# Hybrid SSD, latent attention and routed-expert tower with codebook weights

A Trainium2 kernel in raw Bass, and a series of changes to it. Each change is traced through the code, then its result is given.

The kernel runs a token tower over 16 sequences of 128 tokens: per-vocabulary tables, a state-space layer, a feed-forward layer with weights decoded from a 16-entry codebook, attention, a top-4 router over 64 experts with 64 slots each, and a weighted combine. Five instruction streams (SP, Pool, TensorE, ScalarE, VectorE) run hardware loops that mostly handle two items per trip, with two slots in many SBUF buffers, indexed by `p` or `q`. PSUM banks pass between TensorE and the readers through `act_full`/`act_free` and `dve_full`/`dve_free`. Every other hand-over is an explicit semaphore count: compute instructions add 1 and DMAs add 16. `barrier(e, k)` separates the phases by draining each engine and waiting until all five have added to `phase_end`.

## The inputs

The reference program's inputs, by name, type and shape:

~~~text
x: int32 [16, 128]
L0_tok_emb_table: float32 [128, 512]
L0_tok_norm_weight: float32 [512]
L0_tok_proj_weight: float32 [512, 512]
L0_attn_A_log: float32 [32]
L0_attn_D: float32 [32]
L0_attn_B_w: float32 [64, 512]
L0_attn_B_b: float32 [64]
L0_attn_C_w: float32 [64, 512]
L0_attn_C_b: float32 [64]
L0_attn_dt_w: float32 [32, 512]
L0_attn_dt_b: float32 [32]
L0_attn_out_w: float32 [512, 512]
L0_attn_out_b: float32 [512]
L0_ffn_lut: float32 [16]
L0_ffn_gate_idx: int32 [1376, 512]
L0_ffn_up_idx: int32 [1376, 512]
L0_ffn_down_idx: int32 [512, 1376]
L1_attn_Wcq: float32 [512, 192]
L1_attn_g_q: float32 [192]
L1_attn_Wdq: float32 [192, 512]
L1_attn_Wdqr: float32 [192, 1024]
L1_attn_Wckv: float32 [512, 128]
L1_attn_g_kv: float32 [128]
L1_attn_Wdk: float32 [128, 512]
L1_attn_Wdv: float32 [128, 512]
L1_attn_Wkr: float32 [512, 64]
L1_attn_Wo: float32 [512, 512]
L1_ffn_router_w: float32 [64, 512]
L1_ffn_router_bias: float32 [64]
L1_ffn_gate_w: float32 [64, 128, 512]
L1_ffn_up_w: float32 [64, 128, 512]
L1_ffn_down_w: float32 [64, 512, 128]
L1_ffn_sh_gate_w: float32 [2, 512, 512]
L1_ffn_sh_up_w: float32 [2, 512, 512]
L1_ffn_sh_down_w: float32 [2, 512, 512]
~~~

## The kernel

This version passes the check below. Parts that the changes do not touch are left out, as marked.

~~~python
from contextlib import ExitStack
import concourse.bass as bass
from concourse import mybir
F32 = mybir.dt.float32
I32 = mybir.dt.int32
U32 = mybir.dt.uint32
ALU = mybir.AluOpType
ACT = mybir.ActivationFunctionType
AX = mybir.AxisListType
P = 128
B = 16
D = 512
KD = D // P
V = 128
H0, HP, N0, CH = 32, 16, 64, 64
INTER = 1376
NF = 11
H1, HD, RD = 16, 32, 64
HQ = HD + RD
QL, KVL = 192, 128
E, TOPK, F, CAP = 64, 4, 128, 64
SHF = 1024
EPS_RMS, EPS_LN = 1e-6, 1e-5
CREDIT = 4
LUTN = 520
LUT_COLS = 2 * KD * INTER + NF * D
NCHUNK = LUT_COLS // LUTN
G4 = 4
C_ID, C_GT, C_LE, C_STR, C_ONE, C_TRI, C_IOTA, C_COS, C_SIN, C_P = 0, 128, 256, 384, 512, 640, 704, 768, 832, 896
C_N = 897
class Steps:
    def __init__(self, sem, base=0):
        self.sem, self.base, self.k = sem, base, 0
    def up(self, ins):
        ins.then_inc(self.sem, 1)
        self.k += 1
        return self.base + self.k
    def now(self):
        return self.base + self.k
class Ring:
    def __init__(self, banks, base=0):
        self.banks, self.base, self.k = banks, base, 0
    def take(self):
        n, bank = self.base + self.k, self.banks[self.k % len(self.banks)]
        self.k += 1
        return n, bank
def wait(e, idle, sem, value):
    e.wait_ge(sem, value)
    if not isinstance(value, int):
        e.sem_inc(idle, 1)
def tower(nc, a, out, stop=None):
    with ExitStack() as ctx:
        def sem(name):
            return ctx.enter_context(nc.semaphore(name))
        def sbuf(scope, name, shape, dt=F32):
            return scope.enter_context(nc.sbuf_tensor(name, shape, dt))
# ... lines 57 to 63 left out
        mhalf = sbuf(ctx, "mhalf", [P, 1])
        wslot = sbuf(ctx, "wslot", [P, B, TOPK])
        gslot = sbuf(ctx, "gslot", [P, B, TOPK], I32)
        ident = cst[:, C_ID:C_ID + P]
        psum = ctx.enter_context(nc.psum_tensor("psum", [P, 8, 512], F32))
# ... lines 69 to 161 left out
        topi = sbuf(sr, "topi", [P, 2, 8], U32)
        topf = sbuf(sr, "topf", [P, 2, TOPK])
        hot = sbuf(sr, "hot", [P, 2, TOPK, E])
        hw = sbuf(sr, "hw", [P, 2, TOPK, E])
        msk = sbuf(sr, "msk", [P, 2, E])
        cum = sbuf(sr, "cum", [P, 3, E])
        tk = sbuf(sr, "tk", [P, 2, 8, TOPK])
        tsum = sbuf(sr, "tsum", [P, 2, 2])
        islot = sbuf(sr, "islot", [P, 2, TOPK], I32)
        zrow = sbuf(sr, "zrow", [P, D])
        sr.close()
# ... lines 173 to 180 left out
        sc = ExitStack()
        yk = sbuf(sc, "yk", [P, 2, TOPK, D])
        cix = sbuf(sc, "cix", [P, 2, TOPK], I32)
        cw = sbuf(sc, "cw", [P, 2, TOPK])
        ac = sbuf(sc, "ac", [P, 2, D])
        sc.close()
        d_h = nc.dram_tensor("tab_h", [V, D], F32).ap()
        d_x = nc.dram_tensor("tab_x", [V, D], F32).ap()
        d_s = nc.dram_tensor("tab_s", [V, P], F32).ap()
        d_xg = nc.dram_tensor("slots_x", [E * CAP, D], F32).ap()
        d_y = nc.dram_tensor("slots_y", [E * CAP, D], F32).ap()
        act_full, act_free = sem("act_full"), sem("act_free")
        dve_full, dve_free = sem("dve_full"), sem("dve_free")
        idle = {k: sem(f"idle_{k}") for k in ("pe", "act", "dve", "pool", "sp")}
        dve_step, act_step, pool_step = sem("dve_step"), sem("act_step"), sem("pool_step")
        phase_end = sem("phase_end")
        ld_a, ld_b, ld_c, ld_d, ld_r = (sem(f"ld_{x}") for x in "abcdr")
        var_ready, rstd_ready = sem("var_ready"), sem("rstd_ready")
        ms_ready = sem("ms_ready")
        x_ready = sem("x_ready")
        hraw_ready, dtin_ready, sp_ready, tab_ready, tab_stored = (
            sem(x) for x in ("hraw_ready", "dtin_ready", "sp_ready", "tab_ready", "tab_stored"))
        small_in, hot_ready, mhalf_ready = sem("small_in"), sem("hot_ready"), sem("mhalf_ready")
        cs_ready = sem("cs_ready")
        xh_used = sem("xh_used")
        segr_ready = sem("segr_ready")
        g_ready, xd_ready, y_ready = sem("g_ready"), sem("xd_ready"), sem("y_ready")
        bst_ready = sem("bst_ready")
        l_ready = sem("l_ready")
        qi_ld, xh_ld, we_ld, xe_ld, yk_ld = (
            [sem(f"{x}_{p}") for p in range(2)] for x in ("qi_in", "xh_in", "we_in", "xe_in", "yk_in"))
        qi_used, qm_ready, qt_ready, qt_used, qw_ready, qw_stored = (
            sem(x) for x in ("qi_used", "qm_ready", "qt_ready", "qt_used", "qw_ready", "qw_stored"))
        sg_ready, hT_ready, hT_used, down_full, down_free = (
            sem(x) for x in ("sg_ready", "hT_ready", "hT_used", "down_full", "down_free"))
        lat_ready, rope_ready, mx_ready, o_ready = (sem(x) for x in ("lat_ready", "rope_ready", "mx_ready", "o_ready"))
        nlm_ready, ex_ready, msk_ready, slot_ready, scattered, xg_zero = (
            sem(x) for x in ("nlm_ready", "ex_ready", "msk_ready", "slot_ready", "scattered", "xg_zero"))
        we_used, he_ready, ye_ready, ye_out, sge_ready = (
            sem(x) for x in ("we_used", "he_ready", "ye_ready", "ye_out", "sge_ready"))
        cix_ready, ac_ready, ac_out = (
            sem(x) for x in ("cix_ready", "ac_ready", "ac_out"))
        NLD_A = 13
        def bank(n):
            return psum[:, n, :]
        A_AB, V_AB = [0, 1, 2, 3], [4, 5, 6, 7]
        def barrier(e, k):
            e.drain().then_inc(phase_end, 1)
            e.wait_ge(phase_end, 5 * k)
        block = ctx.enter_context(nc.Block())
        A_B, V_B = 4, 4
        A_BN, V_BN = 8, 4
        A_C, V_C = A_B + B * A_BN, V_B + B * V_BN
        A_CN, V_CN = 3 + NF, 1 + NF
        A_D, V_D = A_C + 4 * A_CN, V_C + 4 * V_CN
        A_DN, V_DN = 20, 8
        A_R, V_R = A_D + B * A_DN, V_D + B * V_DN
        A_RN, V_RN = 1, 2
        A_S, V_S = A_R + B * A_RN, V_R + B * V_RN
        NSH = SHF // P
        A_SN, V_SN = 4 + NSH, NSH
        A_E, V_E = A_S + 4 * A_SN, V_S + 4 * V_SN
        NPAIR = E // 2
        @block.sync
        def _(e):
            W = lambda s, v: wait(e, idle["sp"], s, v)
            for dst, src in ((cst[:], a["consts"]), (emb[:], a["emb"]), (projT[:], a["projT"]),
                             (nw[:], a["nw"].partition_broadcast(P)), (outb[:], a["outb"].partition_broadcast(P)),
                             (bcdtT[:], a["bcdtT"]), (bcb[:], a["bcb"].partition_broadcast(P)),
                             (alog[:], a["alog"].partition_broadcast(P)),
                             (dskip[:], a["dskip"].partition_broadcast(P)),
                             (lutb[:], a["lut"].partition_broadcast(P)), (tokix[:], a["tokix"]),
                             (xtok[:], a["xtok"].partition_broadcast(P)), (owT[:], a["owT"])):
                e.dma_start(dst, src).then_inc(ld_a, 16)
            e.wait_ge(tab_ready, 3)
            e.dma_start(d_h, htabb[:]).then_inc(tab_stored, 16)
            e.dma_start(d_x, xtab[:]).then_inc(tab_stored, 16)
            e.dma_start(d_s, stab[:]).then_inc(tab_stored, 16)
            barrier(e, 1)
            with e.Fori(0, B // 2) as j:
                for c in range(4):
                    n = j * 4 + c
                    off_in, off_out = e.snap(n * LUTN), e.snap((n - 1) * LUTN) if c else None
                    W(qi_used, n + 1)
                    e.dma_start(qi[:, c % 2, :], a["lutidx"][:, bass.ds(off_in, LUTN)]).then_inc(qi_ld[c % 2], 16)
                    if c:
                        W(qw_ready, n)
                        e.dma_start(wreg[:, bass.ds(off_out, LUTN)], qt[:, 0, :]).then_inc(qw_stored, 16)
                n = j * 4 + 3
                off_out = e.snap(n * LUTN)
                W(qw_ready, n + 1)
                e.dma_start(wreg[:, bass.ds(off_out, LUTN)], qt[:, 0, :]).then_inc(qw_stored, 16)
            e.wait_ge(qw_stored, 16 * NCHUNK)
            barrier(e, 2)
            if stop == "B":
                pass
            else:
                for dst, src in ((wq3[:], a["wq3"]), (wdq[:, 0, :], a["wdq"][0:P]), (wdq[0:QL - P, 1, :], a["wdq"][P:QL]),
                                 (wdkv[:], a["wdkv"]), (wo[:], a["wo"]),
                                 (gqb[:], a["gq"].partition_broadcast(P)), (gkb[:], a["gkv"].partition_broadcast(P))):
                    e.dma_start(dst, src).then_inc(ld_d, 16)
                barrier(e, 3)
            if stop not in ("B", "C"):
                e.dma_start(wreg[:, 0:3 * NSH * D], a["shw"]).then_inc(ld_c, 16)
                barrier(e, 4)
            if stop not in ("B", "C", "D"):
                e.dma_start(rwT[:], a["rwT"]).then_inc(ld_r, 16)
                e.dma_start(rb[:], a["rb"].partition_broadcast(P)).then_inc(ld_r, 16)
                e.wait_ge(xg_zero, 1)
                for n in range(E * CAP // P):
                    e.dma_start(d_xg[n * P:(n + 1) * P, :], zrow[:]).then_inc(xg_zero, 16)
                e.wait_ge(xg_zero, 1 + 16 * (E * CAP // P))
                barrier(e, 5)
                barrier(e, 6)
                with e.Fori(0, NPAIR // 2) as j:
                    offs = [(e.snap((2 * j + q) * 2 * P), e.snap((2 * j + q) * P)) for q in range(2)]
                    for q in range(2):
                        n = 2 * j + q
                        W(we_used, n + 1)
                        e.dma_start(wE[:, q, :, :], a["wexp"][bass.ds(offs[q][0], 2 * P), :]
                                    .rearrange("(e p) n -> p e n", p=P)).then_inc(we_ld[q], 16)
                        e.dma_start(xgE[:, q, :], d_xg[bass.ds(offs[q][1], P), :]).then_inc(xe_ld[q], 16)
                    for q in range(2):
                        n = 2 * j + q
                        W(ye_ready, n + 1)
                        e.dma_start(d_y[bass.ds(offs[q][1], P), :], yE[:, q, :]).then_inc(ye_out, 16)
                e.wait_ge(ye_out, 16 * NPAIR)
                barrier(e, 7)
                out_v = out.rearrange("b t d -> (b t) d")
                with e.Fori(0, B // 2) as j:
                    offs = [e.snap((2 * j + q) * P) for q in range(2)]
                    for q in range(2):
                        W(ac_ready, 2 * j + q + 1)
                        e.dma_start(out_v[bass.ds(offs[q], P), :], ac[:, q, :]).then_inc(ac_out, 16)
                e.wait_ge(ac_out, 16 * B)
            else:
                e.dma_start(out.rearrange("b t d -> t b d"), hres[:]).then_inc(ac_out, 16)
                e.wait_ge(ac_out, 16)
        @block.gpsimd
        def _(e):
            W = lambda s, v: wait(e, idle["pool"], s, v)
            st = Steps(pool_step)
            nr = [0]
            def rsqrt(src, k, scale, eps, src_sem, src_val):
                W(src_sem, src_val)
                st.up(e.tensor_scalar(veps[:, k:k + 1], src, scale, eps, ALU.mult, ALU.add))
                W(pool_step, st.now())
                e.tensor_tensor(rstd[:, k:k + 1], veps[:, k:k + 1], mhalf[:], ALU.pow).then_inc(rstd_ready, 1)
            def gather(dst, tab, ix, s):
                e.indirect_dma_start(dst, None, tab, bass.IndirectOffsetOnAxis(ap=ix, axis=0)).then_inc(s, 16)
            e.memset(mhalf[:], -0.5).then_inc(mhalf_ready, 1)
            e.wait_ge(mhalf_ready, 1)
            rsqrt(ssq[:, 0:1], 0, 1.0 / D, EPS_RMS, ms_ready, 1)
            rsqrt(ssq[:, 1:2], 1, 1.0 / D, EPS_RMS, ms_ready, 2)
            rsqrt(mv[:, 0, 1:2], 2, 1.0, EPS_LN, var_ready, 1)
            e.wait_ge(ld_a, 16 * NLD_A)
            e.wait_ge(tab_stored, 48)
            for i in range(B):
                gather(small[:, i, :], d_s, tokix[:, i:i + 1], small_in)
            e.wait_ge(small_in, 16 * B)
            barrier(e, 1)
            with e.Fori(0, B // 2) as j:
                s = Steps(pool_step, j * 2 + 3)
                for p in range(2):
                    i = 2 * j + p
                    W(xh_used, 2 * i + 1)
                    ix = e.snap(i)
                    s.up(e.tensor_copy(ixb[:, p:p + 1], tokix[:, bass.ds(ix, 1)]))
                    W(pool_step, s.now())
                    gather(xg[:, p, :], d_x, ixb[:, p:p + 1], xh_ld[p])
                    gather(hg[:, p, :], d_h, ixb[:, p:p + 1], xh_ld[p])
                for q in range(2):
                    for p in range(2):
# ... lines 354 to 367 left out
            def ln_pairs(base, seen, n_pairs):
                with e.Fori(0, n_pairs) as j:
                    s = Steps(pool_step, j * 2 + base)
                    for p in range(2):
                        W(var_ready, seen + 1 + 2 * j + p)
                        s.up(e.tensor_scalar(veps[:, p:p + 1], mv[:, p, 1:2], 1.0, EPS_LN, ALU.mult, ALU.add))
                        W(pool_step, s.now())
                        e.tensor_tensor(rstd[:, p:p + 1], veps[:, p:p + 1], mhalf[:], ALU.pow).then_inc(rstd_ready, 1)
# ... lines 376 to 398 left out
            with e.Fori(0, B // 2) as j:
# ... lines 400 to 405 left out
                for p in range(2):
                    W(slot_ready, 2 * j + p + 1)
                    for k in range(TOPK):
                        e.indirect_dma_start(d_xg, bass.IndirectOffsetOnAxis(ap=islot[:, p, k:k + 1], axis=0),
                                             xn[:, p, :], None, bounds_check=E * CAP - 1,
                                             oob_is_err=False).then_inc(scattered, 16)
            base += B
            e.wait_ge(scattered, 16 * TOPK * B)
            barrier(e, 5)
            ln_pairs(base, 1 + 3 * B, B // 2)
# ... lines 416 to 418 left out
            with e.Fori(0, B // 2) as j:
                for p in range(2):
                    W(cix_ready, 2 * j + p + 1)
                    for k in range(TOPK):
                        gather(yk[:, p, k, :], d_y, cix[:, p, k:k + 1], yk_ld[p])
        @block.tensor
        def _(e):
            W = lambda s, v: wait(e, idle["pe"], s, v)
            def fill(ring, free, depth):
                n, b = ring.take()
                W(free, n - depth + 1 + CREDIT)
                return n, psum[:, b, :]
            def turn(dst, src, w=P):
                return e.transpose(dst, src, ident[0:w, 0:w])
# ... lines 433 to 557 left out
            def base_h(groups_before, nf):
                return groups_before * NF
# ... lines 560 to 682 left out
            barrier(e, 6)
            with e.Fori(0, NPAIR // 2) as j:
                ra, rv = Ring([0, 1, 2, 3], A_E + j * 4), Ring([4, 5, 6, 7], V_E + j * 4)
                got = {}
# ... lines 687 to 711 left out
            barrier(e, 7)
        @block.scalar
        def _(e):
            W = lambda s, v: wait(e, idle["act"], s, v)
            def drawn(ring):
                n, b = ring.take()
                W(act_full, n + 1)
                return psum[:, b, :]
            def give(ins):
                ins.then_inc(act_free, 1)
            def copy(dst, src):
                return e.activation(dst, src, ACT.Copy)
            e.sem_inc(act_free, CREDIT)
            e.wait_ge(ld_a, 16 * NLD_A)
            ra = Ring(A_AB)
            e.activation(junk[:], emb[:], ACT.Square, accum_out=ssq[:, 0:1]).then_inc(ms_ready, 1)
            give(copy(eT[:].rearrange("p a b -> p (a b)"), drawn(ra)))
            e.wait_ge(hraw_ready, 1)
            e.wait_ge(ms_ready, 1)
            e.activation(junk[:], hraw[:], ACT.Square, accum_out=ssq[:, 1:2]).then_inc(ms_ready, 1)
            give(copy(xtT[:].rearrange("p a b -> p (a b)"), drawn(ra)))
            e.wait_ge(dtin_ready, 1)
            e.activation(sp4[:, 1, :], sp4[:, 0, :], ACT.Exp).then_inc(act_step, 1)
            e.wait_ge(act_step, 1)
            e.activation(sp4[:, 2, :], sp4[:, 1, :], ACT.Ln, bias=1.0).then_inc(sp_ready, 1)
            e.activation(alog[:], alog[:], ACT.Exp).then_inc(sp_ready, 1)
            for dst in (ecs, dec):
                give(e.activation(dst[:].rearrange("p a b -> p (a b)"), drawn(ra), ACT.Exp))
            barrier(e, 1)
            with e.Fori(0, B // 2) as j:
                ra = Ring(A_AB, A_B + j * 2 * A_BN)
                done = 0
                def look(c):
                    n = 4 * j + c
                    W(qm_ready, n + 1)
                    W(qw_stored, 16 * n)
                    for t in range(8):
                        if t == 1:
                            W(qt_used, n + 1)
                        e.activation(qt[:, t, :], qm[:, 0, :], ACT.Identity, scale=lutd[:, t:t + 1],
                                     bias=lutb[:, 2 * t:2 * t + 1]).then_inc(qt_ready, 1)
                for p in range(2):
                    give(copy(bt[:, p, :], drawn(ra)[0:N0, 0:P]))
                    give(copy(ct[:, p, :], drawn(ra)[0:N0, 0:P]))
                    copy(bst[:, p, :], small[0:CH, bass.ds(e.snap(2 * j + p), 1), 0:N0].rearrange("p a n -> p (a n)")).then_inc(bst_ready, 1)
                look(0)
                for q in range(2):
                    for p in range(2):
                        for hh in range(2):
                            ps = drawn(ra)
                            h = 16 * q + 8 * hh
                            e.activation(lg[:, p, h:h + 8, :].rearrange("p a b -> p (a b)"), ps, ACT.Exp).then_inc(act_free, 1)
                    look(1 + q)
                for p in range(2):
                    give(copy(stt[:, p, :], drawn(ra)[0:N0, :]))
                look(3)
                for p in range(2):
                    give(copy(xdt[:, p, :], drawn(ra)))
            barrier(e, 2)
            if stop == "B":
                return
            def ffn(base_a, na, nf, rows, groups_before, act_t):
                with e.Fori(0, 4) as g:
                    ra = Ring([0, 1], base_a + g * na)
                    for q in range(act_t):
                        give(copy(xT[:, :, q * P:(q + 1) * P], drawn(ra).rearrange("p (a b) -> p a b", a=KD)))
                    for f in range(nf):
                        m = rows(f)
                        ps = drawn(ra)
                        if f >= 2:
                            W(hT_ready, groups_before * NF + g * nf + f - 1)
                        e.activation(sg[0:m, f % 2, :], ps[0:m, :], ACT.Silu).then_inc(act_free, 1)
# ... lines 784 to 787 left out
            SC = float(HQ) ** -0.5
# ... lines 789 to 833 left out
            barrier(e, 5)
            ffn(A_S, A_SN, NSH, lambda f: P, 4, 4)
            barrier(e, 6)
            with e.Fori(0, NPAIR // 2) as j:
                ra = Ring([0, 1, 2, 3], A_E + j * 4)
                for q in range(2):
                    give(copy(xgT[:, q, :, :].rearrange("p a b -> p (a b)"), drawn(ra)))
                for q in range(2):
                    ps = drawn(ra)
                    e.activation(sgE[:, q, :], ps[:, 0:P], ACT.Silu).then_inc(act_free, 1)
            barrier(e, 7)
        @block.vector
        def _(e):
            W = lambda s, v: wait(e, idle["dve"], s, v)
            tt, ts, stt_ = e.tensor_tensor, e.tensor_scalar, e.scalar_tensor_tensor
            st = Steps(dve_step)
            def link(ins):
                v = st.up(ins)
                W(dve_step, v)
            def drawn(ring):
                n, b = ring.take()
                W(dve_full, n + 1)
                return psum[:, b, :]
            def give(ins):
                ins.then_inc(dve_free, 1)
            def spread(x, h, w):
                return x.unsqueeze(2).to_broadcast([x.shape[0], h, w])
            def stats(src, k):
                link(e.bn_stats(stat[:, k, 0:6], src))
                e.bn_aggr(mv[:, k, :], stat[:, k, 0:6]).then_inc(var_ready, 1)
            e.sem_inc(dve_free, CREDIT)
            e.sem_inc(down_free, CREDIT)
            e.sem_inc(qi_used, 2)
            e.sem_inc(qt_used, 1)
            e.sem_inc(xh_used, 3)
            e.wait_ge(ld_a, 16 * NLD_A)
            rv = Ring(V_AB)
            e.wait_ge(rstd_ready, 1)
            stt_(e1[:], emb[:], rstd[:, 0:1], nw[:], ALU.mult, ALU.mult).then_inc(x_ready, 1)
            tt(lutd[:], lutb[:].rearrange("p (a b) -> p a b", b=2)[:, :, 1], lutb[:].rearrange("p (a b) -> p a b", b=2)[:, :, 0],
               ALU.subtract)
            ts(onehot[:], xtok[:], cst[:, C_P:C_P + 1], None, ALU.is_equal).then_inc(hot_ready, 1)
            ps = drawn(rv)
            t = e.tensor_copy(hraw[:], ps)
            t.then_inc(hraw_ready, 1)
            e.wait_ge(hraw_ready, 1)
            e.sem_inc(dve_free, 1)
            e.wait_ge(rstd_ready, 2)
            link(ts(htab[:], hraw[:], rstd[:, 1:2], None, ALU.mult))
            tt(htabb[:], htab[:], outb[:], ALU.add).then_inc(tab_ready, 1)
            stats(htab[:], 0)
            e.wait_ge(var_ready, 1)
            e.wait_ge(rstd_ready, 3)
            t = ts(xtab[:], htab[:], mv[:, 0, 0:1], rstd[:, 2:3], ALU.subtract, ALU.mult)
            t.then_inc(x_ready, 1)
            e.wait_ge(x_ready, 2)
            ps = drawn(rv)
            link(tt(bc[:], ps[:, 0:160], bcb[:], ALU.add))
            e.sem_inc(dve_free, 1)
            link(ts(sp4[:, 3, :], bc[:, 128:160], -1.0, None, ALU.mult))
            tt(sp4[:, 0, :], sp4[:, 3, :], bc[:, 128:160], ALU.min).then_inc(dtin_ready, 1)
            e.tensor_copy(stab[:, 0:64], bc[:, 0:64])
            e.wait_ge(sp_ready, 2)
            link(stt_(stab[:, 64:96], bc[:, 128:160], 0.0, sp4[:, 2, :], ALU.max, ALU.add))
            link(stt_(stab[:, 96:128], stab[:, 64:96], -1.0, alog[:], ALU.mult, ALU.mult))
            e.drain().then_inc(tab_ready, 2)
            e.sem_inc(dve_free, 2)
            e.sem_inc(dve_full, 2)
            barrier(e, 1)
            base = st.now()
            stc = [st]
            def link(ins):
                v = stc[0].up(ins)
                W(dve_step, v)
            BPER = SSD_LINKS
# ... lines 909 to 911 left out
                def masks(c):
                    n = 4 * j + c
                    W(qi_ld[c % 2], 32 * j + 16 * (c // 2) + 16)
                    for b in (3, 2, 1, 0):
                        t = ts(qm[:, b, :], qi[:, c % 2, :], 1 << b, None, ALU.bitwise_and)
                    link(t)
                    e.sem_inc(qm_ready, 1)
                    e.sem_inc(qi_used, 1)
                def pick(c):
                    n = 4 * j + c
                    W(qt_ready, 8 * n + 8)
                    for lv, w in ((1, 1), (2, 2), (3, 4)):
                        for t in range(0, 8, 2 * w):
                            x = e.copy_predicated(qt[:, t, :], qm[:, lv, :], qt[:, t + w, :])
                        link(x)
                    e.sem_inc(qw_ready, 1)
                    e.sem_inc(qt_used, 1)
# ... lines 929 to 978 left out
            def norm(ii, q, seen_v, seen_r, seen_full, out_sem):
                pass
# ... lines 981 to 1026 left out
            HR = RD // 2
            with e.Fori(0, B // 2) as j:
                stc[0] = Steps(dve_step, base + j * D_PERIOD)
                rv = Ring(V_AB, V_D + j * 2 * V_DN)
                RB = 3 + B
# ... lines 1032 to 1078 left out
                        ts(nmx[:, p, 4 * g:4 * g + 4], mx[:, p, 4 * g:4 * g + 4], -float(HQ) ** -0.5, None, ALU.mult).then_inc(mx_ready, 1)
                for p in range(2):
                    W(act_free, A_D + j * 2 * A_DN + at[3] + p + 1 + CREDIT)
                    link(e.reciprocal(ri[:, p, :], rs[:, p, :]))
                    ps = drawn(rv)
                    link(tt(ob[:, p, :].rearrange("p (h w) -> p h w", w=HD), ps.rearrange("p (h w) -> p h w", w=HD),
                            spread(ri[:, p, :], H1, HD), ALU.mult))
                    e.sem_inc(dve_free, 1)
                    e.sem_inc(o_ready, 1)
                for p in range(2):
                    ii = e.snap(2 * j + p)
                    hrow = hres[:, bass.ds(ii, 1), :].rearrange("p a d -> p (a d)")
                    ps = drawn(rv)
                    link(tt(hrow, ps, hrow, ALU.add))
                    e.sem_inc(dve_free, 1)
                assert stc[0].k == D_PERIOD, stc[0].k
            base += B // 2 * D_PERIOD
            barrier(e, 4)
            if stop == "D":
                return
            e.wait_ge(ld_r, 32)
            stc[0] = Steps(dve_step, base)
            link(e.memset(cum[:, 2, :], 0.0))
            base += 1
            iota = cst[:, C_IOTA:C_IOTA + E]
            with e.Fori(0, B // 2) as j:
                stc[0] = Steps(dve_step, base + j * R_PERIOD)
                rv = Ring([4, 5], V_R + j * 2 * V_RN)
                RB = 3 + B + 2 * B
                link(e.tensor_copy(cum[:, 0, :], cum[:, 2, :]))
                for p in range(2):
                    ii = e.snap(2 * j + p)
                    hrow = hres[:, bass.ds(ii, 1), :].rearrange("p a d -> p (a d)")
                    link(e.bn_stats(stat[:, p, 0:6], hrow))
                    e.bn_aggr(mv[:, p, :], stat[:, p, 0:6]).then_inc(var_ready, 1)
                W(scattered, 16 * 2 * TOPK * j)
                for p in range(2):
                    ii = e.snap(2 * j + p)
                    hrow = hres[:, bass.ds(ii, 1), :].rearrange("p a d -> p (a d)")
                    W(rstd_ready, RB + 2 * j + p + 1)
                    W(var_ready, 1 + 2 * B + 2 * j + p + 1)
                    ts(xn[:, p, :], hrow, mv[:, p, 0:1], rstd[:, p:p + 1], ALU.subtract, ALU.mult).then_inc(x_ready, 1)
                for p in range(2):
                    ps = drawn(rv)
                    e.tensor_copy(lgt[:, p, :], ps[:, 0:E])
                    link(tt(bia[:, p, :], ps[:, 0:E], rb[:], ALU.add))
                    e.sem_inc(dve_free, 1)
                    link(e.tensor_reduce(nlm[:, p:p + 1], lgt[:, p, :], AX.X, ALU.max, negate=True))
                    e.sem_inc(nlm_ready, 1)
                    link(e.max(top[:, p, :], bia[:, p, :]))
                    link(e.max_index(topi[:, p, :], top[:, p, :], bia[:, p, :]))
                    link(e.tensor_copy(topf[:, p, :], topi[:, p, 0:TOPK]))
                    link(tt(hot[:, p, :, :], iota.unsqueeze(1).to_broadcast([P, TOPK, E]),
                            spread(topf[:, p, :], TOPK, E), ALU.is_equal))
                    link(e.tensor_reduce(msk[:, p, :], hot[:, p, :, :].rearrange("p k e -> p e k"), AX.X, ALU.add))
                    e.sem_inc(msk_ready, 1)
                    link(tt(cum[:, p + 1, :], cum[:, p, :], msk[:, p, :], ALU.add))
                    e.sem_inc(msk_ready, 1)
                for p in range(2):
                    ii = e.snap(2 * j + p)
                    W(ex_ready, 2 * j + p + 1)
                    link(tt(hw[:, p, :, :], hot[:, p, :, :], ex[:, p, :].unsqueeze(1).to_broadcast([P, TOPK, E]), ALU.mult))
                    link(e.tensor_reduce(tk[:, p, 0, :], hw[:, p, :, :], AX.X, ALU.add))
                    link(e.tensor_reduce(tsum[:, p, 0:1], tk[:, p, 0, :], AX.X, ALU.add))
                    link(e.reciprocal(tsum[:, p, 1:2], tsum[:, p, 0:1]))
                    ps = drawn(rv)
                    link(tt(hw[:, p, :, :], hot[:, p, :, :], ps[:, 0:E].unsqueeze(1).to_broadcast([P, TOPK, E]), ALU.mult))
                    e.sem_inc(dve_free, 1)
                    link(e.tensor_reduce(tk[:, p, 1, :], hw[:, p, :, :], AX.X, ALU.add))
                    link(ts(tk[:, p, 2, :], tk[:, p, 1, :], float(CAP), None, ALU.is_lt))
                    link(stt_(tk[:, p, 3, :], topf[:, p, :], float(CAP), tk[:, p, 1, :], ALU.mult, ALU.add))
                    link(tt(tk[:, p, 4, :], tk[:, p, 3, :], tk[:, p, 2, :], ALU.mult))
                    e.tensor_copy(gslot[:, bass.ds(ii, 1), :].rearrange("p a k -> p (a k)"), tk[:, p, 4, :])
                    stt_(wslot[:, bass.ds(ii, 1), :].rearrange("p a k -> p (a k)"), tk[:, p, 0, :], tsum[:, p, 1:2], tk[:, p, 2, :], ALU.mult, ALU.mult)
                    link(ts(tk[:, p, 5, :], tk[:, p, 2, :], -2.0 * E * CAP, 2.0 * E * CAP, ALU.mult, ALU.add))
                    link(tt(islot[:, p, :], tk[:, p, 4, :], tk[:, p, 5, :], ALU.add))
                    e.sem_inc(slot_ready, 1)
                assert stc[0].k == R_PERIOD, stc[0].k
            base += B // 2 * R_PERIOD
            barrier(e, 5)
            ffn(base, V_S, V_SN, NSH, 2 + 3 * B, 3 + 4 * B, lambda f: P, 4, 4, A_S, A_SN)
            base += 4 * FFN_LINKS
            e.sem_inc(we_used, 2)
            barrier(e, 6)
            with e.Fori(0, NPAIR // 2) as j:
                stc[0] = Steps(dve_step, base + j * 4)
                rv = Ring([4, 5, 6, 7], V_E + j * 4)
                for q in range(2):
                    n = 2 * j + q
                    ps = drawn(rv)
                    W(act_free, A_E + j * 4 + 2 + q + 1 + CREDIT)
                    link(tt(hE[:, q, :], sgE[:, q, :], ps[:, 0:P], ALU.mult))
                    e.sem_inc(dve_free, 1)
                    e.sem_inc(he_ready, 1)
                W(ye_out, 32 * j)
                for q in range(2):
                    link(e.tensor_copy(yE[:, q, :], drawn(rv)))
                    e.sem_inc(dve_free, 1)
                    e.sem_inc(ye_ready, 1)
                    e.sem_inc(we_used, 1)
            base += NPAIR // 2 * 4
            barrier(e, 7)
            with e.Fori(0, B // 2) as j:
                stc[0] = Steps(dve_step, base + j * 10)
                for p in range(2):
                    ii = e.snap(2 * j + p)
                    W(ac_out, 32 * j)
                    e.tensor_copy(cw[:, p, :], wslot[:, bass.ds(ii, 1), :].rearrange("p a k -> p (a k)"))
                    link(e.tensor_copy(cix[:, p, :], gslot[:, bass.ds(ii, 1), :].rearrange("p a k -> p (a k)")))
                    e.sem_inc(cix_ready, 1)
                for p in range(2):
                    ii = e.snap(2 * j + p)
                    W(yk_ld[p], 64 * j + 64)
                    for k in range(TOPK):
                        link(stt_(ac[:, p, :], yk[:, p, k, :], cw[:, p, k:k + 1],
                                  ac[:, p, :] if k else hres[:, bass.ds(ii, 1), :].rearrange("p a d -> p (a d)"),
                                  ALU.mult, ALU.add))
                    e.sem_inc(ac_ready, 1)
def rows0(f):
    return P if f < NF - 1 else INTER - (NF - 1) * P
SSD_LINKS = 28
FFN_LINKS = 8
D_LAT = (3, 8)
D_PERIOD = 48
D_STEPS0 = 6 + 8 * SSD_LINKS + 4 * FFN_LINKS
R_PERIOD = 41
def constants():
    import numpy as np
    c = np.zeros((P, C_N), np.float32)
    k, m = np.arange(P)[:, None], np.arange(P)[None, :]
    same = (k // CH) == (m // CH)
    c[:, C_ID:C_ID + P] = k == m
    c[:, C_GT:C_GT + P] = same & (k > m)
    c[:, C_LE:C_LE + P] = same & (k <= m)
    c[:, C_STR:C_STR + P] = k < m
    c[:, C_ONE:C_ONE + P] = 1.0
    c[:, C_TRI:C_TRI + CH] = (k % CH) <= m[:, :CH]
    c[:, C_IOTA:C_IOTA + E] = m[:, :E]
    inv = np.float32(1.0) / np.float32(10000.0) ** (np.arange(0, RD, 2, dtype=np.float32) / np.float32(RD))
    ang = np.arange(P, dtype=np.float32)[:, None] * inv[None, :]
    c[:, C_COS:C_COS + RD] = np.concatenate([np.cos(ang)] * 2, 1)
    c[:, C_SIN:C_SIN + RD] = np.concatenate([-np.sin(ang), np.sin(ang)], 1)
# ... lines 1221 to 1225 left out
    def tiles(w):
        return np.ascontiguousarray(w.reshape(-1, P, w.shape[1]).transpose(1, 0, 2))
# ... lines 1228 to 1251 left out
    def expert(w):
        return w.transpose(0, 2, 1).reshape(E, KD, P, F).transpose(0, 2, 1, 3).reshape(E, P, KD * F)
# ... lines 1254 to 1256 left out
def kernel(**inputs):
    import concourse.bacc as bacc
    from concourse.bass_utils import run_bass_kernel_spmd
    arrays = arrange(inputs)
    nc = bacc.Bacc("TRN2", target_bir_lowering=False, num_devices=1)
    a = {k: nc.dram_tensor(f"in_{k}", v.shape, mybir.dt.from_np(v.dtype), kind="ExternalInput").ap()
         for k, v in arrays.items()}
    out = nc.dram_tensor("out_h", (B, P, D), F32, kind="ExternalOutput").ap()
    tower(nc, a, out)
    r = run_bass_kernel_spmd(nc, [{f"in_{k}": v for k, v in arrays.items()}], core_ids=[0])
    return r.results[0]["out_h"]
~~~

## The check

Each version is built for the chip and then run in the instruction-level simulator with its race detector on. The run must end, and the outputs must be finite and agree with the reference within bounds. A version can fail by a data race (a PSUM bank conflict among them), a semaphore race, a deadlock, NaN or inf, wrong values, a read of memory that it has not written, or a refusal by the build. The simulator fills memory that was never written with NaN and refuses most reads of bytes that still belong to an earlier tile.

## Change 1, to the kernel above

~~~diff
--- before.py
+++ after.py
@@ -270,7 +270,7 @@
                 off_out = e.snap(n * LUTN)
                 W(qw_ready, n + 1)
                 e.dma_start(wreg[:, bass.ds(off_out, LUTN)], qt[:, 0, :]).then_inc(qw_stored, 16)
-            e.wait_ge(qw_stored, 16 * NCHUNK)
+            e.wait_ge(qw_stored, 16 * NCHUNK + 1)
             barrier(e, 2)
             if stop == "B":
                 pass
@@ -304,7 +304,7 @@
                         n = 2 * j + q
                         W(ye_ready, n + 1)
                         e.dma_start(d_y[bass.ds(offs[q][1], P), :], yE[:, q, :]).then_inc(ye_out, 16)
-                e.wait_ge(ye_out, 16 * NPAIR)
+                e.wait_ge(ye_out, 16 * NPAIR + 1)
                 barrier(e, 7)
                 out_v = out.rearrange("b t d -> (b t) d")
                 with e.Fori(0, B // 2) as j:
@@ -312,10 +312,10 @@
                     for q in range(2):
                         W(ac_ready, 2 * j + q + 1)
                         e.dma_start(out_v[bass.ds(offs[q], P), :], ac[:, q, :]).then_inc(ac_out, 16)
-                e.wait_ge(ac_out, 16 * B)
+                e.wait_ge(ac_out, 16 * B + 1)
             else:
                 e.dma_start(out.rearrange("b t d -> t b d"), hres[:]).then_inc(ac_out, 16)
-                e.wait_ge(ac_out, 16)
+                e.wait_ge(ac_out, 17)
         @block.gpsimd
         def _(e):
             W = lambda s, v: wait(e, idle["pool"], s, v)
@@ -744,7 +744,7 @@
                 def look(c):
                     n = 4 * j + c
                     W(qm_ready, n + 1)
-                    W(qw_stored, 16 * n)
+                    W(qw_stored, 16 * n + 1)
                     for t in range(8):
                         if t == 1:
                             W(qt_used, n + 1)
@@ -866,6 +866,8 @@
             e.sem_inc(qi_used, 2)
             e.sem_inc(qt_used, 1)
             e.sem_inc(xh_used, 3)
+            for s in (qw_stored, ye_out, ac_out):
+                e.sem_inc(s, 1)
             e.wait_ge(ld_a, 16 * NLD_A)
             rv = Ring(V_AB)
             e.wait_ge(rstd_ready, 1)
@@ -1111,7 +1113,6 @@
                     hrow = hres[:, bass.ds(ii, 1), :].rearrange("p a d -> p (a d)")
                     link(e.bn_stats(stat[:, p, 0:6], hrow))
                     e.bn_aggr(mv[:, p, :], stat[:, p, 0:6]).then_inc(var_ready, 1)
-                W(scattered, 16 * 2 * TOPK * j)
                 for p in range(2):
                     ii = e.snap(2 * j + p)
                     hrow = hres[:, bass.ds(ii, 1), :].rearrange("p a d -> p (a d)")
@@ -1153,6 +1154,7 @@
                     link(ts(tk[:, p, 5, :], tk[:, p, 2, :], -2.0 * E * CAP, 2.0 * E * CAP, ALU.mult, ALU.add))
                     link(tt(islot[:, p, :], tk[:, p, 4, :], tk[:, p, 5, :], ALU.add))
                     e.sem_inc(slot_ready, 1)
+                W(scattered, 16 * 2 * TOPK * (j + 1))
                 assert stc[0].k == R_PERIOD, stc[0].k
             base += B // 2 * R_PERIOD
             barrier(e, 5)
@@ -1170,7 +1172,7 @@
                     link(tt(hE[:, q, :], sgE[:, q, :], ps[:, 0:P], ALU.mult))
                     e.sem_inc(dve_free, 1)
                     e.sem_inc(he_ready, 1)
-                W(ye_out, 32 * j)
+                W(ye_out, 32 * j + 1)
                 for q in range(2):
                     link(e.tensor_copy(yE[:, q, :], drawn(rv)))
                     e.sem_inc(dve_free, 1)
@@ -1182,7 +1184,7 @@
                 stc[0] = Steps(dve_step, base + j * 10)
                 for p in range(2):
                     ii = e.snap(2 * j + p)
-                    W(ac_out, 32 * j)
+                    W(ac_out, 32 * j + 1)
                     e.tensor_copy(cw[:, p, :], wslot[:, bass.ds(ii, 1), :].rearrange("p a k -> p (a k)"))
                     link(e.tensor_copy(cix[:, p, :], gslot[:, bass.ds(ii, 1), :].rearrange("p a k -> p (a k)")))
                     e.sem_inc(cix_ready, 1)
~~~

The change adds one to `qw_stored`, `ye_out` and `ac_out` at the vector engine's start, raises the waits on them by one, and moves the `scattered` wait to the iteration's end with `j + 1`. Two things are to be checked: whether every wait on those three semaphores still implies the stores it counts, and whether the awaited scatters can complete without later vector-engine work.

The added `e.sem_inc(s, 1)` stands before the vector engine's `barrier(e, 1)`, and every store on the three semaphores is issued after SP's. Each sum is thus 1 plus 16 per store. ACT's `16 * n + 1` needs stores 0 to n - 1 in full, since store n waits for `qw_ready` at n + 1, which follows `look` of chunk n. `32 * j + 1` on `ye_out` and on `ac_out` is reached before trip j's `ye_ready` or `ac_ready`, when only 2j stores exist. The final waits, 16 * 32 + 1 twice and 16 * 16 + 1, equal the full sums, as does 17 on the early-stop branch. Each wait still implies its stores.

The moved wait follows both `e.sem_inc(slot_ready, 1)` of its trip, and Pool's scatters wait on `slot_ready` up to `2 * j + 2`. All 8 can be issued, and they complete without later vector work. Their sum through trip j is exactly 128 * (j + 1), so the next trip rewrites `xn` and `islot` only after all have completed.

Verdict: it passes the check.

Result: the version passed the check.

## Change 2, to the kernel above

~~~diff
--- before.py
+++ after.py
@@ -1111,7 +1111,6 @@
                     hrow = hres[:, bass.ds(ii, 1), :].rearrange("p a d -> p (a d)")
                     link(e.bn_stats(stat[:, p, 0:6], hrow))
                     e.bn_aggr(mv[:, p, :], stat[:, p, 0:6]).then_inc(var_ready, 1)
-                W(scattered, 16 * 2 * TOPK * j)
                 for p in range(2):
                     ii = e.snap(2 * j + p)
                     hrow = hres[:, bass.ds(ii, 1), :].rearrange("p a d -> p (a d)")
@@ -1153,6 +1152,7 @@
                     link(ts(tk[:, p, 5, :], tk[:, p, 2, :], -2.0 * E * CAP, 2.0 * E * CAP, ALU.mult, ALU.add))
                     link(tt(islot[:, p, :], tk[:, p, 4, :], tk[:, p, 5, :], ALU.add))
                     e.sem_inc(slot_ready, 1)
+                W(scattered, 16 * 2 * TOPK * (j + 1))
                 assert stc[0].k == R_PERIOD, stc[0].k
             base += B // 2 * R_PERIOD
             barrier(e, 5)
~~~

The change moves the vector engine's `scattered` wait from before the writes of `xn` to the end of the routing iteration, and raises its value to `16 * 2 * TOPK * (j + 1)`. Two things are to be checked: whether all scatters counted there can be issued and completed without later vector-engine work, and whether every rewrite of `xn` and `islot` follows the scatters that read them.

Pool's scatters of trip j are gated by `W(slot_ready, 2 * j + p + 1)`. The vector engine raises `slot_ready` once for each `p`, and both increments precede the new wait. Earlier in the trip it has already taken Pool's statistics through `W(rstd_ready, RB + 2 * j + p + 1)`. The scatters read `xn` and `islot`, both written by then. So Pool can issue all `2 * TOPK` = 8 of them, and they complete while the vector engine stands at the wait. After trip j the sum is 8 * 16 * (j + 1) = 128 * (j + 1), exactly the awaited value; the last trip asks for 1024, equal to Pool's `16 * TOPK * B`. No circle forms.

The `ts` that rewrites `xn[:, p, :]` in trip j + 1, and the `tt` that rewrites `islot[:, p, :]` there, follow the wait at the end of trip j in the vector engine's program. Because the value equals the full sum, no scatter increment is outstanding when it passes. Trip 0 has no earlier scatters; its removed wait asked for 0. `W` does not touch `stc[0].k`, so the assert on `R_PERIOD` holds.

Verdict: it passes the check.

Result: the version passed the check.

## Change 3, on top of change 1

~~~diff
--- before.py
+++ after.py
@@ -1172,7 +1172,7 @@
                     link(tt(hE[:, q, :], sgE[:, q, :], ps[:, 0:P], ALU.mult))
                     e.sem_inc(dve_free, 1)
                     e.sem_inc(he_ready, 1)
-                W(ye_out, 32 * j + 1)
+                W(ye_out, 32 * j)
                 for q in range(2):
                     link(e.tensor_copy(yE[:, q, :], drawn(rv)))
                     e.sem_inc(dve_free, 1)
~~~

The change lowers the vector engine's wait before the writes of `yE` from `32 * j + 1` to `32 * j`, while the initial increment of `ye_out` stays. Two things are to be checked: whether `ye_out` at `32 * j` implies that every earlier store from `yE` to `d_y` has completed, and whether `wait_ge(ye_out, 16 * NPAIR + 1)` still covers all stores before `yk` is gathered.

`ye_out` holds 1 plus 16 for each of two stores per trip, so all earlier stores give `32 * j + 1`; the count `32 * j` alone leaves one engine's increment open. Another chain closes it. SP issues the stores of trip j - 1 before the `xgE` loads of trip j, on one queue, and both span 128 partitions, hence all 16 DMA engines. The Trainium skill's page "DMA: Bandwidth & Descriptors" states that an engine's semaphore increment lands only after every earlier write from that engine. A full `xe_ld[q]` therefore implies those stores and their increments.

The version it starts from is free of races, so the transposes of `xgE` follow `xe_ld[q]`. ACT copies them into `xgT`, and `W(act_free, A_E + j * 4 + 2 + q + 1 + CREDIT)` at q = 1 covers both copies. It precedes the `ye_out` wait, so the count already stands at `32 * j + 1`.

SP's final wait asks for 16 * 32 + 1 = 513, the full sum, before `barrier(e, 7)`. Pool gathers `yk` after `cix_ready`, which the vector engine raises behind that barrier.

Verdict: it passes the check.

Result: the version passed the check.

## Change 4, on top of change 1

~~~diff
--- before.py
+++ after.py
@@ -1184,7 +1184,7 @@
                 stc[0] = Steps(dve_step, base + j * 10)
                 for p in range(2):
                     ii = e.snap(2 * j + p)
-                    W(ac_out, 32 * j + 1)
+                    W(ac_out, 32 * j)
                     e.tensor_copy(cw[:, p, :], wslot[:, bass.ds(ii, 1), :].rearrange("p a k -> p (a k)"))
                     link(e.tensor_copy(cix[:, p, :], gslot[:, bass.ds(ii, 1), :].rearrange("p a k -> p (a k)")))
                     e.sem_inc(cix_ready, 1)
~~~

The change lowers the vector engine's `ac_out` wait in the last loop from `32 * j + 1` to `32 * j`, while the initial increment of `ac_out` stays. Two things are to be checked: whether the previous iteration's gathers have finished with `cix` before it is rewritten, and whether `ac_out` at `32 * j` implies that every earlier store from `ac` has completed before `stt_` rewrites `ac`.

Pool issues `TOPK` = 4 gathers per `p`, each adding 16 to `yk_ld[p]` and reading `cix[:, p, k:k+1]`. The vector engine passes `W(yk_ld[p], 64 * j + 64)` for both `p` in trip j before trip j + 1 begins. The gathers that read the old `cix` have then all completed, so its rewrite is ordered.

`ac_out` begins at 1, and SP stores `ac[:, 0, :]` and `ac[:, 1, :]` once per trip, adding 16 each. In trip 1 the full sum is 1 + 32 = 33, while `W(ac_out, 32 * j)` asks for 32. As the DMA engines post their increments one by one, 31 of the 32 satisfy it, leaving one engine's share of a store outstanding. In this loop SP issues only these stores, and the vector engine waits on nothing else that counts them: `yk_ld[p]` counts gathers. The wait therefore no longer implies that `ac` has been read out before `stt_` rewrites `ac[:, p, :]`. It can pass part-way through the stores of trip 0, which is a semaphore race.

Verdict: it fails with a semaphore race.

Result: the version failed with a semaphore race.

~~~text
SemaphoreRace: DVE (I-5118) waits for semaphore $176 ac_out >= 32, which can be met part-way through SP (I-266) (incremented it to 17), SP (I-277) (incremented it to 33): on hardware the wait may pass before all of it has landed.
~~~
